# A change to a kernel

A Trainium2 kernel in raw Bass. Each change is traced through the code before it is run; then its result is given, and at the end why.

## The inputs

From the reference program:

~~~python
kernel_name = 'mk_early_fusion_embed_d1_tok_img256_r4_a2ace6'
~~~

The reference program's inputs, by name, type and shape:

~~~text
x: float32 [8, 64, 64, 64]
x_txt: int32 [8, 128]
L0_tok_Wq: float32 [64, 64]
L0_tok_bq: float32 [64]
L0_tok_Wk: float32 [64, 64]
L0_tok_bk: float32 [64]
L0_tok_Wv: float32 [64, 64]
L0_tok_bv: float32 [64]
L0_tok_Wo: float32 [64, 64]
L0_tok_bo: float32 [64]
L0_txt_shared_embedding: float32 [12504, 64]
L0_txt_hash_weights_table: float32 [25000, 2]
L0_attn_Wf: float32 [64, 512]
L0_attn_Uf: float32 [128, 512]
L0_attn_bf: float32 [512]
L0_attn_Wb: float32 [64, 512]
L0_attn_Ub: float32 [128, 512]
L0_attn_bb: float32 [512]
L0_attn_Wd: float32 [256, 512]
L0_attn_Ud: float32 [128, 512]
L0_attn_bd: float32 [512]
L0_attn_Wo: float32 [128, 64]
L0_attn_bo: float32 [64]
L0_ffn_attention_mask: float32 [8, 1, 1, 1024]
L0_ffn_wr: float32 [64, 1]
L0_ffn_br: float32 [1]
L0_ffn_w1: float32 [64, 256]
L0_ffn_b1: float32 [256]
L0_ffn_w2: float32 [256, 64]
L0_ffn_b2: float32 [64]
~~~

## The kernel

This version passes the check below. Parts that the changes do not touch are left out, as marked.

~~~python
from contextlib import ExitStack
import concourse.bass as bass
from concourse import mybir
F32 = mybir.dt.float32
F16 = mybir.dt.float16
BF16 = mybir.dt.bfloat16
I32 = mybir.dt.int32
ALU = mybir.AluOpType
ACT = mybir.ActivationFunctionType
AX = mybir.AxisListType
B, D, W = 8, 64, 64
GS, NH = 8, 8
T_IMG, T_TXT = (W // GS) ** 2, 128
T = T_IMG + T_TXT
# ... lines 15 to 18 left out
TOK = T * B
CH_T = 16
CC = CH_T * B
CHUNKS = T // CH_T
TXT_CHUNKS = T_TXT // CH_T
IMG_CHUNKS = T_IMG // CH_T
HALF = T // 2
KEEP = max(1, int(0.5 * T)) - 1
# ... lines 27 to 32 left out
H_SCALE = 2.0 ** 15
U_SCALE = 2.0 ** 4
X_SCALE = 2.0 ** 12
W_SCALE = H_SCALE * U_SCALE / X_SCALE
SEED_SCALE = 2.0 ** 5
SEED_IDENT = H_SCALE * U_SCALE / SEED_SCALE
Z_ACT = 0.5 / (H_SCALE * U_SCALE)
NEG = -30000.0
ROOT_MAGIC = float(0x5f3759df)
GELU_C, GELU_S = 0.044715, 0.7978845608028654
# ... lines 43 to 65 left out
EARLY = 2
BLOCKS = PAIRS * 4
def build(nc, xg, xt, ids, table, hashw, packa, packb, packc, biasx, maskc, out):
    with ExitStack() as ctx:
        def sb(name, shape, dt=F32):
            return ctx.enter_context(nc.sbuf_tensor(name, shape, dt))
# ... lines 72 to 79 left out
        mk = sb("mk", [2, 640], F16)
# ... lines 81 to 125 left out
        irt, iru, i_three = [sb(n, [128, 1]) for n in ("irt", "iru", "i_three")]
        ett, etu, e_three = [sb(n, [128, TXT_CHUNKS // 2]) for n in ("ett", "etu", "e_three")]
        XK = sb("XK", [128, TOK], F16)
        XC = sb("XC", [128, TOK], F16)
        WK = sb("WK", [128, 2 * 512], F16)
        WC = sb("WC", [128, 2 * 512], F16)
        ident16 = sb("ident16", [128, 128], F16)
        Ua = sb("Ua", [128, 3 * 512], F16)
        Ul = sb("Ul", [128, 3 * 512], F16)
        Wda = sb("Wda", [128, 2 * 512], F16)
        Wdl = sb("Wdl", [128, 2 * 512], F16)
        G = [sb(f"G{d}", [128, 2, 5, B]) for d in range(2)]
        prod = [sb(f"prod{d}", [128, 2, B]) for d in range(2)]
        osc = [sb(f"osc{d}", [128, B]) for d in range(2)]
# ... lines 140 to 145 stand in the diff
        sq = sb("sq", [D, CC])
        cen = sb("cen", [D, CC])
        var, var_nh, rstd, rt, ru, three_half = [sb(n, [128, 1]) for n in ("var", "var_nh", "rstd", "rt", "ru", "three_half")]
        xn = sb("xn", [65, CC])
# ... lines 150 to 156 stand in the diff
        parts = sb("parts", [128, CC])
        ab = sb("ab", [128, CHUNKS * 128])
        wcol = sb("wcol", [HALF, 2 * B])
        beats = [[sb(f"beats{j}{i}", [HALF, HALF * B], BF16) for i in range(2)] for j in range(2)]
        equal = [sb(f"equal{j}", [HALF, HALF * B], BF16) for j in range(2)]
        tie = [sb(f"tie{j}", [HALF, HALF * B], BF16) for j in range(2)]
        ones16 = sb("ones16", [HALF, 2], BF16)
        keep = sb("keep", [128, CHUNKS])
        fin = sb("fin", [128, CHUNKS, D])
        zA, zB, p_small, p_a, p_b, p_x0, p_x1, p_t = [psum(n) for n in (
            "zA", "zB", "p_small", "p_a", "p_b", "p_x0", "p_x1", "p_t")]
        p_x = [p_x0, p_x1]
        s_ca, s_cu, s_ce, s_cd, s_cl, s_cb, s_cc, s_bias, s_mask, s_ids = [sem("s_" + n) for n in (
            "ca", "cu", "ce", "cd", "cl", "cb", "cc", "bias", "mask", "ids")]
        s_xg = [sem(f"s_xg{i}") for i in range(BUFS)]
        s_xt = [sem(f"s_xt{i}") for i in range(BUFS)]
        L = {n: [sem(f"s_{n}{d}") for d in range(2)] for n in (
            "zgfi zo gates ogate prod cell osc tanhc ha hfull hb".split())}
        S = {n: sem("s_" + n) for n in (
            "consts qsum q_mm qm k_mm qk score_mm negmax exp rsum pt_mm pt y_mm yrow yt_mm ys_up ys_down o_mm h1 "
            "m2_mm m2 btok ident16 wk wc ua ul bias_hi bias_lo "
# ... lines 178 to 184 stand in the diff
        AHEAD = STRIPS - 2
        STEADY = range(-3, AHEAD)
        UP, DOWN = slice(0, D), slice(D, 128)
        def after(queue, semaphore, count):
            if count > 0:
                queue.wait_ge(semaphore, count)
        def g_block(ap, n):
            return ap.rearrange("p (n c) -> p n c", n=n)[:, :, 0:128]
        def fio_blocks(ap, n):
            return ap.rearrange("p (n c) -> p n c", n=n)[:, :, 128:512]
        def strip_queries(n):
            return qsum[:, n * 32:n * 32 + 32]
        def txt_cols(tile, rows, j):
            return tile[rows, T_IMG * B + j * 512:T_IMG * B + j * 512 + 512]
        p_cen = p_x1
        ROOTS = slice(TXT_CHUNKS // 2, TXT_CHUNKS + EARLY)
        LATE = range(EARLY, IMG_CHUNKS)
        BESIDE_CHUNKS = 4
        CENTRE_AT = {EARLY: (19, 20), EARLY + 1: (53, 54)}
        SPREAD_AT = {EARLY: (34, 35), EARLY + 1: (67, 68)}
        def decoder_weights(n):
            net, g, half = n // 8, n % 8 // 2, n % 2
            c = slice(g * 128 + half * 64, g * 128 + half * 64 + 64)
            src = A(("Ud", "Wd0", "Wd1")[net])[:, c]
            at = (2 * 512 if net == 0 else (net - 1) * 512) + c.start
            high, low = (Ua, Ul) if net == 0 else (Wda, Wdl)
            return src, high[:, at:at + 64], low[:, at:at + 64], (2.0 if g == 0 else 1.0) * U_SCALE
# ... lines 212 to 219 stand in the diff
            return wcol[:, 8 * j:8 * j + 8].rearrange("p (o b) -> p o b", o=1).broadcast_to([HALF, n, B])
        def tb(ap):
            return ap[:, :].rearrange("p (t b) -> p t b", b=B)
        def earlier(lo, hi):
            return A("before", HALF)[:, lo:hi].rearrange("p (t o) -> p t o", o=1).broadcast_to([HALF, hi - lo, B])
        STORE_CHUNKS = 3
        BEATS = 7
        def store(queue, c):
            k0, k1 = STORE_CHUNKS * c, STORE_CHUNKS * (c + 1)
            queue.wait_ge(S["fin"], k1)
            queue.dma_start(out[k0 * CC:k1 * CC, :].rearrange("(k p) d -> p k d", p=128),
                            fin[:, k0:k1, :]).then_inc(S["out"], 16)
        @block.sync
# ... lines 233 to 268 left out
        def _(pool):
# ... lines 270 to 299 left out
            for k in range(2):
                c = slice(k * B, k * B + B)
                h_(pool.tensor_tensor(hx[:, c], hp[:, c], idf[:, :], ALU.subtract))
                h_(pool.tensor_tensor(hx[:, c], hx[:, c], small[:, :], ALU.mult))
            h_(pool.tensor_tensor(hp[:, :], hp[:, :], hx[:, :], ALU.subtract))
# ... lines 305 to 307 left out
            def gathers(k0, k1, landed):
                for k in reversed(range(k0, k1)):
                    for h in range(2):
                        pool.indirect_dma_start(
                            out=emb[:, h, k, :], out_offset=None, in_=table,
                            in_offset=bass.IndirectOffsetOnAxis(ap=hidx[:, h * B + k:h * B + k + 1], axis=0)
                        ).then_inc(landed, 16)
                    pool.indirect_dma_start(
                        out=hwt[:, k, :], out_offset=None, in_=hashw,
                        in_offset=bass.IndirectOffsetOnAxis(ap=widx[:, k:k + 1], axis=0)
# ... lines 318 to 326 left out
            def text_centred(n, j):
# ... lines 328 to 331 left out
                pool.tensor_tensor(txtn[:, c, :], txt[:, c, :],
                                   tmean[:, c].rearrange("p (b o) -> p b o", o=1).broadcast_to([128, half, D]),
                                   ALU.subtract).then_inc(S["tcen"], 1)
# ... lines 335 to 337 left out
            for d in range(2):
                pool.memset(G[d][:, :, 0:4, :], 0.0).then_inc(L["gates"][d], 1)
                pool.memset(G[d][:, :, 4, :], 0.0).then_inc(L["ogate"][d], 1)
                pool.memset(ha[d][:, :], 0.0).then_inc(L["ha"][d], 1)
                pool.memset(hb[d][:, :], 0.0).then_inc(L["hb"][d], 1)
# ... lines 343 to 366 left out
            pool.tensor_scalar(A("Wo"), A("Wo"), 1.0 / H_SCALE, None, ALU.mult).then_inc(S["small_w"], 1)
# ... lines 368 to 402 left out
            pool.wait_ge(S["equal"], 3)
            pool.tensor_tensor(tb(tie[1]), tb(equal[1]), earlier(0, HALF), ALU.mult).then_inc(S["pool_beats"], 1)
        @block.tensor
        def _(pe):
            def mm(o, l, r, start=True, stop=True):
                return pe.matmul(o, l, r, start=start, stop=stop, skip_group_check=True)
            def query(n):
                pe.wait_ge(S["qsum"], n + 1)
                after(pe, S["qm"], n)
                mm(p_small[:, 0:32], A("wq"), strip_queries(n)).then_inc(S["q_mm"], 1)
            def query_key(n):
                pe.wait_ge(S["qm"], n + 1)
                after(pe, S["qk"], n)
                mm(p_a[:, :], A("wk"), qm[:, :]).then_inc(S["k_mm"], 1)
            def scores(n):
                pe.wait_ge(S["qk"], n + 1)
                after(pe, S["exp"], n)
                mm(p_b[:, :], mk[:, 0:128], mk[:, 128:640], stop=False)
                for j in range(4):
                    for p in range(PAIRS):
                        r = j * PAIRS + p
                        last = mm(p_b[32 * p:32 * p + 32, j * 128:j * 128 + 128], qk[:, 32 * r:32 * r + 32],
# ... lines 425 to 432 left out
            def pixel_sums(n):
# ... lines 434 to 436 left out
                for j in range(4):
                    for p in range(PAIRS):
                        r = j * PAIRS + p
                        last = mm(zA[32 * p:32 * p + 32, j * 128:j * 128 + 128],
# ... lines 441 to 449 left out
            def attn_out(n):
                after(pe, S["h1"], n)
                for e in range(2):
                    mm(zB[0:D, 32 * e:32 * e + 32], A(f"res{e}"), strip_queries(n), start=(e == 0), stop=False)
# ... lines 454 to 457 left out
                for q in range(4):
                    last = mm(zB[0:D, 0:64], M2[:, q * 64:q * 64 + 64], ysb[:, q * 64:q * 64 + 64], start=False)
                last.then_inc(S["o_mm"], 1)
            def last_probs_out(j):
                if j == 0:
                    pe.wait_ge(S["exp"], STRIPS)
                ins = pe.transpose(p_b[:, j * 128:j * 128 + 128], prob[:, j * 128:j * 128 + 128], A("ident"))
                if j == 3:
                    ins.then_inc(S["pt_mm"], 1)
            def last_pixel_sums(j, h):
# ... lines 468 to 471 left out
                for p in range(PAIRS):
                    r = (j * PAIRS + p) * 128 + 64 * h
                    ins = mm(p_b[32 * p:32 * p + 32, j * 128 + 64 * h:j * 128 + 64 * h + 64],
# ... lines 475 to 489 left out
            def late_attn_out(n, k, o):
# ... lines 491 to 496 left out
                if k < 2:
                    mm(o[0:D, 32 * k:32 * k + 32], A(f"res{k}"), strip_queries(n), start=(k == 0), stop=False)
# ... lines 499 to 503 left out
                ins = mm(o[0:D, 0:64], M2[:, q * 64:q * 64 + 64], ysb[:, q * 64:q * 64 + 64], start=False)
                if q == 3:
                    ins.then_inc(S["o_mm"], 1)
            def value_out_weights():
                pe.wait_ge(s_cc, 16)
                for half in range(2):
                    mm(p_x1[half * D:half * D + D, 0:256], Cc("wv"), Cc("woh")[:, half * 256:half * 256 + 256], start=True)
                mm(p_x1[0:D, 256:257], Cc("wo"), Cc("bv"), start=False).then_inc(S["m2_mm"], 1)
            def centre(c0, c1, o):
                mm(o[:, c0 * CC:c1 * CC], Bc("center"), h1T[:, c0 * CC:c1 * CC]).then_inc(S["cen"], 1)
            def variances(c0, c1, o):
                for k in range(c0, c1):
                    last = mm(o[:, k:k + 1], sqT[:, k * CC:k * CC + CC], Bc("mean")[:, 0:1])
                last.then_inc(S["var"], 1)
            def spread_roots(c0, c1, col, o):
                for k in range(c0, c1):
                    last = mm(o[:, k * CC:k * CC + CC], col[:, k - c0:k - c0 + 1].broadcast_to([128, 128]), A("ident"))
                last.then_inc(S["bc_mm"], 1)
            def text_raw(j, m):
# ... lines 523 to 528 left out
                ins = pe.transpose(p_b[0:D, m * 128:m * 128 + 128], txt[:, 4 * j + m, :], A("ident"))
# ... lines 530 to 534 left out
            def keep_clock(n):
                for _ in range(n):
                    mm(p_x0[:, 0:128], A("ident"), A("ident"))
# ... lines 538 to 578 left out
            def beside(hs):
# ... lines 580 to 589 left out
                elif hs in (43, 44):
                    late_attn_out(STRIPS - 1, hs - 43, p_b)
                elif hs in range(47, 51):
                    late_attn_out(STRIPS - 1, hs - 45, p_b)
# ... lines 594 to 606 left out
                for c in LATE:
                    q = c - EARLY
                    if hs in CENTRE_AT[c]:
# ... lines 610 to 616 left out
                        ins = mm(p_t[:, h * 64:h * 64 + 64], Bc("center"), h1T[:, c * CC + h * 64:c * CC + h * 64 + 64])
                        if h == 1:
                            ins.then_inc(S["cen"], 1)
                    elif hs == CENTRE_AT[c][1] + 3:
                        pe.wait_ge(S["sq"], 2 + q)
                        mm(p_t[:, CC:CC + 1], sqT[:, c * CC:c * CC + CC], Bc("mean")[:, 0:1]).then_inc(S["var"], 1)
                    elif hs in SPREAD_AT[c]:
# ... lines 624 to 626 left out
                        ins = mm(p_t[:, 256 + h * 64:320 + h * 64], rcol[:, c:c + 1].broadcast_to([128, 128]),
# ... lines 628 to 636 left out
            def U(part, net, g):
                return part[:, net * 512 + g * 128:net * 512 + g * 128 + 128]
            def z(g, d, par):
                c = par * B if g == 3 else (par * 3 + g) * B
                return (o_bank if g == 3 else z_bank)[d][:, c:c + B]
            def z_pair(g, d):
                bank = o_bank[d][:, 0:2 * B] if g == 3 else z_bank[d][:, 0:6 * B]
# ... lines 644 to 646 left out
            def seed(rows, t):
                pe.wait_ge(L["gates"][0], t + 1)
                for part in range(2):
                    mm(zA[:, 0:24], ident16[:, :], rows(part)[:, 0:24], start=(part == 0))
                pe.wait_ge(L["ogate"][0], t + 1)
                for part in range(2):
                    mm(zB[:, 0:B], ident16[:, :], rows(part)[:, 24:32], start=(part == 0))
            def inputs(d, t, first=False):
                token = t if d == 0 else -t + (T - 2)
                cols = bass.ds(token * B, 2 * B)
                pe.wait_ge(L["gates"][d], t + 1)
                for g in range(4):
                    if g == 3:
                        pe.wait_ge(L["ogate"][d], t + 1)
                    w = slice(d * 512 + g * 128, d * 512 + g * 128 + 128)
                    xk, xc = [x[:, cols].rearrange("p (s b) -> p s b", s=2) for x in (XK, XC)]
                    mm(z_pair(g, d), WK[:, w], xk, start=(g in (0, 3)))
                    last = mm(z_pair(g, d), WC[:, w], xc, start=False)
                    if first and g == 2:
# ... lines 666 to 684 stand in the diff
                    t = c * CH_T + u
                    begin = extra is not None and t == 0
                    if not begin:
                        recur(0, 0, t, u % 2)
                    if u % 2 == 0:
                        inputs(1, t, begin)
                    if extra is not None:
                        extra(2 * CH_T * c + 2 * u)
                    if not begin:
                        recur(1, 1, t, u % 2)
                    if u % 2 == 1 and (ahead or u < CH_T - 1):
                        inputs(0, c * CH_T + (u + 1))
                    if extra is not None:
                        extra(2 * CH_T * c + 2 * u + 1)
# ... lines 699 to 716 left out
            for d in range(2):
                pe.wait_ge(L["ha"][d], T + 1)
                pe.wait_ge(L["hb"][d], T + 1)
            pe.wait_ge(S["ud_hi"], WEIGHT_PIECES)
            pe.wait_ge(S["ud_lo"], WEIGHT_PIECES)
            pe.wait_ge(S["tt_copy"], 2)
            pe.wait_ge(S["small_w"], 5)
            pe.wait_ge(S["ident16"], 1)
            for g in range(4):
                for d in range(2):
                    c = slice(d * 512 + g * 128, d * 512 + g * 128 + 128)
                    for part, state in ((Wda, ha), (Wdl, ha), (Wda, hb)):
                        last = mm(p_t[:, 8 * g:8 * g + 8], part[:, c], state[d][:, :],
                                  start=(g == 0 and d == 0 and part is Wda and state is ha))
            last.then_inc(S["lat"], 1)
# ... lines 732 to 759 stand in the diff
            def dec_body(k, behind, extra={}):
                for u in range(CH_T):
                    seed(lambda part: zcs[part][:, :], k * CH_T + (T + u))
                    if behind:
# ... lines 764 to 770 stand in the diff
                for b in range(B):
                    last = pe.transpose(p_t[0:HALF, 256 + 8 * hf + b:256 + 8 * hf + b + 1], rivals[:, hf, :, b],
                                        A("ident", 1)[:, 0:1])
                last.then_inc(S["wc_mm"], 1)
            dec_body(0, False)
            with pe.Fori(1, CHUNKS - 1) as k:
# ... lines 777 to 783 stand in the diff
            pe.wait_ge(S["ab"], CHUNKS)
            pe.wait_ge(S["beats"], BEATS)
            pe.wait_ge(S["pool_beats"], 1)
            for k in range(CHUNKS):
                ih, c = k // (CHUNKS // 2), (k % (CHUNKS // 2)) * CC
                for m, part in enumerate((beats[0][ih], beats[1][ih], tie[ih])):
                    last = mm(p_small[:, k:k + 1], part[:, c:c + CC], ones16[:, 0:1], start=(k == 0 and m == 0))
            last.then_inc(S["rank"], 1)
        @block.scalar
        def _(act):
            def query_key(n):
                act.wait_ge(S["k_mm"], n + 1)
                after(act, S["score_mm"], n)
                act.copy(qk[:, :], p_a[:, :]).then_inc(S["qk"], 1)
            def exps(n):
# ... lines 799 to 801 left out
                for j in range(4):
                    c = j * 128
                    last = act.activation(prob[:, c:c + 128], p_b[:, c:c + 128], ACT.Exp, bias=negmax[:, j:j + 1],
                                          accum_out=esum[:, n % 2, j:j + 1])
                last.then_inc(S["exp"], 1)
            def probs(n):
                act.wait_ge(S["pt_mm"], n + 1)
                after(act, S["y_mm"], n)
                act.copy(probT[:, :], p_t[:, :]).then_inc(S["pt"], 1)
            def sums(n):
# ... lines 812 to 814 left out
                for j in range(4):
                    last = act.activation(yrow[:, j * 128:j * 128 + 128], zA[:, j * 128:j * 128 + 128], ACT.Copy,
                                          scale=rsum[:, n % 2, j:j + 1])
                last.then_inc(S["yrow"], 1)
            def sums_up(n):
                act.wait_ge(S["yt_mm"], n + 1)
                after(act, S["o_mm"], n)
                for half in range(2):
                    last = act.copy(ysb[half * D:half * D + D, :].rearrange("c (q e n) -> c e q n", q=4, e=2)[:, 0, :, :],
                                    p_x0[UP, :].rearrange("c (n m) -> c m n", m=16)[:, 4 * half:4 * half + 4, :])
                last.then_inc(S["ys_up"], 1)
            def scaled(dst, src, n, scale, done):
                act.activation(g_block(dst, n), g_block(src, n), ACT.Copy, scale=2.0 * scale).then_inc(done, 1)
                act.activation(fio_blocks(dst, n), fio_blocks(src, n), ACT.Copy, scale=scale).then_inc(done, 1)
            def squares(q, c0, c1, o):
                act.wait_ge(S["cen"], q)
                act.activation(sqT[:, c0 * CC:c1 * CC], o[0:D, c0 * CC:c1 * CC], ACT.Square).then_inc(S["sq"], 1)
            def roots(q, c0, c1, o):
                act.wait_ge(S["bc_mm"], q)
                act.copy(spread[:, c0 * CC:c1 * CC], o[:, c0 * CC:c1 * CC]).then_inc(S["spread"], 1)
            def image_high(q, c0, c1):
                act.wait_ge(S["xs"], q)
                act.copy(XK[:, c0 * CC:c1 * CC], xs[:, c0 * CC:c1 * CC]).then_inc(S["xk_img"], 1)
            def sums_part(n, k):
# ... lines 839 to 843 left out
                ins = act.copy(ysb[half * D:half * D + D, :].rearrange("c (q e n) -> c e q n", q=4, e=2)[:, e, :, :],
# ... lines 845 to 849 left out
            def last_exps(j):
# ... lines 851 to 855 left out
                ins = act.activation(prob[:, c:c + 128], p_b[:, c:c + 128], ACT.Exp, bias=negmax[:, j:j + 1],
# ... lines 857 to 859 left out
            def last_probs(j):
# ... lines 861 to 863 left out
                ins = act.copy(probT[:, j * 128:j * 128 + 128], p_b[:, j * 128:j * 128 + 128])
                if j == 3:
                    ins.then_inc(S["pt"], 1)
            def last_sums(j):
# ... lines 868 to 872 left out
                ins = act.activation(yrow[:, j * 128:j * 128 + 128], p_b[:, j * 128:j * 128 + 128], ACT.Copy,
                                     scale=rsum[:, n % 2, j:j + 1])
                if j == 3:
                    ins.then_inc(S["yrow"], 1)
            def decoder_high(n):
                if n == 0:
                    act.wait_ge(s_cd, 16)
                src, high, _, scale = decoder_weights(n)
                act.activation(high, src, ACT.Copy, scale=scale).then_inc(S["ud_hi"], 1)
            act.wait_ge(s_ca, 16)
            act.activation(ident16[:, :], A("ident"), ACT.Copy, scale=SEED_IDENT).then_inc(S["ident16"], 1)
            act.wait_ge(s_bias, 32)
            scaled(WC[DOWN, :], bw[DOWN, :], 2, W_SCALE, S["bias_hi"])
            for i in STEADY:
# ... lines 887 to 892 left out
                if i == -1:
                    act.wait_ge(S["m2_mm"], 1)
                    act.copy(M2[:, :], p_x1[:, 0:256]).then_inc(S["m2"], 1)
# ... lines 896 to 903 left out
                if i == AHEAD - 4:
                    act.wait_ge(s_cu, 16)
                    scaled(Ua[:, 0:1024], ca[:, PA["Uf"][0]:PA["Ub"][1]], 2, U_SCALE, S["ua"])
# ... lines 907 to 911 left out
            act.activation(txt_cols(XK, slice(0, 128), 1), p_t[:, :], ACT.Copy, scale=X_SCALE).then_inc(S["xk_txt"], 1)
# ... lines 913 to 915 left out
            def beside(hs):
# ... lines 917 to 920 left out
                elif hs in range(16, 20):
# ... lines 922 to 924 left out
                    act.activation(txt_sq[:, k, :], txt[:, k, :], ACT.Square, bias=tmean[:, k:k + 1],
# ... lines 926 to 930 left out
                elif hs in range(61, 65):
# ... lines 932 to 934 left out
                    ins = act.activation(txt_cols(XK, slice(0, 128), 0)[:, m * CC:m * CC + CC], p_x1[:, m * CC:m * CC + CC],
                                         ACT.Copy, scale=X_SCALE)
                    if m == 3:
                        ins.then_inc(S["xk_txt"], 1)
                elif hs in (66, 67, 68, 70):
# ... lines 940 to 942 left out
                    ins = act.copy(txt_cols(h1T, UP, 1)[:, m * CC:m * CC + CC], p_b[0:D, m * CC:m * CC + CC])
                    if m == 3:
                        ins.then_inc(S["tt_copy"], 1)
                elif hs in range(78, 82):
# ... lines 947 to 949 left out
                    ins = act.copy(txt_cols(h1T, UP, 0)[:, m * CC:m * CC + CC], p_b[0:D, m * CC:m * CC + CC])
# ... lines 951 to 954 left out
                for c in LATE:
                    q = c - EARLY
                    if hs == CENTRE_AT[c][1] + (0 if q == 0 else 1):
                        act.wait_ge(S["cen"], 2 + q)
                        act.activation(sqT[:, c * CC:c * CC + CC], p_t[0:D, 0:CC], ACT.Square).then_inc(S["sq"], 1)
                    elif hs == SPREAD_AT[c][1] + 1:
                        act.wait_ge(S["bc_mm"], 2 + q)
                        act.copy(spread[:, c * CC:c * CC + CC], p_t[:, 256:256 + CC]).then_inc(S["spread"], 1)
                    elif hs in range(SPREAD_AT[c][1] + 4, SPREAD_AT[c][1] + 6):
                        h = hs - SPREAD_AT[c][1] - 4
                        if h == 0:
                            act.wait_ge(S["xs"], 2 + q)
                        at = c * CC + h * 64
# ... lines 968 to 982 stand in the diff
                        step(d, c * CH_T + u, u % 2, u % 2)
                        if extra is not None:
                            extra(2 * CH_T * c + 2 * u + d)
            for c in range(BESIDE_CHUNKS):
                enc_body(c, beside)
# ... lines 988 to 1018 stand in the diff
        @block.vector
        def _(v):
            def group_sums(n):
                v.wait_ge(s_xg[n % BUFS], 16 * (n // BUFS + 1))
                for g in range(2):
                    last = v.tensor_reduce(
                        strip_queries(n).rearrange("q (r g) -> q r g", g=2)[:, :, g],
                        X[:, n % BUFS, :].rearrange("q (r w h) -> q r w h", r=BLOCKS, h=16)[:, :, :, GS * g:GS * g + GS],
                        AX.XY, ALU.add)
                last.then_inc(S["qsum"], 1)
            def query(n):
                v.wait_ge(S["q_mm"], n + 1)
                after(v, S["k_mm"], n)
# ... lines 1032 to 1035 left out
            def maxima(n):
                v.wait_ge(S["score_mm"], n + 1)
                after(v, S["exp"], n)
                v.tensor_reduce(negmax[:, :], p_b[:, :].rearrange("p (j m) -> p j m", j=4), AX.X, ALU.max,
# ... lines 1040 to 1129 left out
            def image_low(q, c):
                if c.start % CC == 0:
                    v.wait_ge(S["xk_img"], q)
                return v.tensor_tensor(XK[DOWN, c], xs[DOWN, c], XK[DOWN, c], ALU.subtract)
            def text_low(k, h0, h1, o):
                at, m = (IMG_CHUNKS + k) * CC, k % 4 * CC
                if h0 == 0:
                    v.wait_ge(S["xk_txt"], 1 if k >= 4 else 2)
                v.scalar_tensor_tensor(XK[DOWN, at + h0:at + h1], o[DOWN, m + h0:m + h1], X_SCALE, XK[DOWN, at + h0:at + h1],
                                       ALU.mult, ALU.subtract)
# ... lines 1140 to 1148 left out
            def decoder_low(n):
                v.wait_ge(S["ud_hi"], n + 1)
                src, high, low, scale = decoder_weights(n)
                v.scalar_tensor_tensor(low, src, scale, high, ALU.mult, ALU.subtract).then_inc(S["ud_lo"], 1)
            def lows(dst, src, high, n, scale, done):
                v.scalar_tensor_tensor(g_block(dst, n), g_block(src, n), 2.0 * scale, g_block(high, n), ALU.mult,
                                       ALU.subtract).then_inc(done, 1)
                v.scalar_tensor_tensor(fio_blocks(dst, n), fio_blocks(src, n), scale, fio_blocks(high, n), ALU.mult,
                                       ALU.subtract).then_inc(done, 1)
# ... lines 1158 to 1161 left out
            for i in STEADY:
# ... lines 1163 to 1170 left out
                if i == AHEAD - 3:
                    v.wait_ge(S["ua"], 2)
                    lows(Ul[:, 0:1024], ca[:, PA["Uf"][0]:PA["Ub"][1]], Ua[:, 0:1024], 2, U_SCALE, S["ul"])
# ... lines 1174 to 1206 left out
            def beside(hs):
# ... lines 1208 to 1238 left out
                elif hs in (50, 51):
                    tokens_part(STRIPS - 1, hs - 50, p_b)
# ... lines 1241 to 1244 left out
                for c in LATE:
                    q, var_at, at = c - EARLY, CENTRE_AT[c][1] + 3, SPREAD_AT[c][1]
                    if hs in range(var_at, var_at + 4):
                        late_root(c, hs - var_at)
                    elif hs in (at + 2, at + 3):
                        h = hs - at - 2
                        ins = normalised(2 + q, slice(c * CC + 64 * h, c * CC + 64 * h + 64), p_t[:, 64 * h:64 * h + 64])
                        if h == 1:
                            ins.then_inc(S["xs"], 1)
                    elif hs == at + 4:
                        image_ones(2 + q, c)
                    elif hs in (at + 6, at + 7):
                        h = hs - at - 6
                        ins = image_low(2 + q, slice(c * CC + 64 * h, c * CC + 64 * h + 64))
                        if h == 1:
                            ins.then_inc(S["x_img"], 1)
            def products(d, t, par):
                v.wait_ge(L["gates"][d], t + 2)
                v.scalar_tensor_tensor(prod[d][:, :, :], G[d][:, par, 2:4, :], 1.0, G[d][:, par, 0:2, :], ALU.add,
                                       ALU.mult).then_inc(L["prod"][d], 1)
            def cell(d, t, par):
# ... lines 1266 to 1274 stand in the diff
                v.wait_ge(L["osc"][d], t + 1)
                v.tensor_tensor(ha[d][:, :], osc[d][:, :], tc[d], ALU.mult).then_inc(L["ha"][d], 1)
                v.tensor_tensor(h_out, osc[d][:, :], tc[d], ALU.mult).then_inc(L["hfull"][d], 1)
# ... lines 1278 to 1283 stand in the diff
                    state_high(0, t, H[0][:, :])
                    products(1, t, par)
                    state_low(0, t, H[0][:, :])
                    cell(1, t, par)
                    scaled_o(1, t, par)
                    if extra is not None:
                        extra(2 * CH_T * c + 2 * u)
                    state_high(1, t, H[1][:, :])
                    if ahead or u < CH_T - 1:
                        products(0, c * CH_T + (u + 1), 1 - par)
                    state_low(1, t, H[1][:, :])
                    if ahead or u < CH_T - 1:
                        cell(0, c * CH_T + (u + 1), 1 - par)
                        scaled_o(0, c * CH_T + (u + 1), 1 - par)
                    if extra is not None:
                        extra(2 * CH_T * c + 2 * u + 1)
            products(0, 0, 0)
            cell(0, 0, 0)
            scaled_o(0, 0, 0)
            for c in range(BESIDE_CHUNKS):
                enc_body(c, True, beside)
            with v.Fori(BESIDE_CHUNKS, CHUNKS - 1) as c:
                enc_body(c, True)
            enc_body(CHUNKS - 1, False)
            v.wait_ge(S["lat"], 1)
            v.scalar_tensor_tensor(zc[:, :].rearrange("p (g b) -> p g b", g=4), p_t[:, 0:32].rearrange("p (g b) -> p g b", g=4),
                                   SEED_SCALE / (H_SCALE * U_SCALE),
# ... lines 1311 to 1319 stand in the diff
            def mlp(u, k):
                if u == 0:
# ... lines 1322 to 1328 stand in the diff
                    v.wait_ge(S["varp"], 2 * k + 1)
                    v.tensor_scalar(ru[:, :].bitcast(I32), var[:, :].bitcast(I32), 1, None,
                                    ALU.logical_shift_right).then_inc(S["varp"], 1)
# ... lines 1332 to 1354 stand in the diff
                                           wrow[D:128, bass.ds(k * CC, CC)], ALU.add, ALU.mult).then_inc(S["bt"], 1)
            def dec_body(k, behind, extra=None):
                for u in range(CH_T):
# ... lines 1358 to 1366 stand in the diff
                        v.tensor_copy(hist[:, 0:B], H[0][:, :]).then_inc(S["first_h"], 1)
                    if extra is not None:
                        extra(u)
            def rival_columns(hf):
                v.wait_ge(S["wc_mm"], hf + 1)
                v.tensor_copy(wcol[:, 8 * hf:8 * hf + 8], p_t[0:HALF, 256 + 8 * hf:256 + 8 * hf + 8]).then_inc(S["wcol"], 1)
            def compare(dst, i, j, op, lo=0, hi=HALF):
                return v.tensor_tensor(tb(dst)[:, lo:hi, :], own(i)[:, lo:hi, :],
                                       rival(j, hi - lo), op)
            def ties(j, lo=0, hi=HALF):
                return v.tensor_tensor(tb(tie[j])[:, lo:hi, :], tb(equal[j])[:, lo:hi, :], earlier(lo, hi), ALU.mult)
            def first_half_ranks(u):
                mid = HALF // 2
                if u == 4:
                    rival_columns(0)
                elif u == 5:
                    v.wait_ge(S["wcol"], 1)
                    compare(equal[0], 0, 0, ALU.is_equal, 0, mid).then_inc(S["equal"], 1)
                elif u == 10:
                    compare(equal[0], 0, 0, ALU.is_equal, mid, HALF).then_inc(S["equal"], 1)
                elif u in (12, 13):
                    h = u - 12
                    compare(beats[0][0], 0, 0, ALU.is_lt, mid * h, mid * (h + 1)).then_inc(S["beats"], 1)
                elif u in (14, 15):
                    h = u - 14
                    v.wait_ge(S["equal"], 2)
                    ties(0, mid * h, mid * (h + 1)).then_inc(S["beats"], 1)
            dec_body(0, False)
            with v.Fori(1, CHUNKS - 1) as k:
                dec_body(k, True)
# ... lines 1397 to 1403 stand in the diff
            compare(beats[0][1], 1, 0, ALU.is_le).then_inc(S["beats"], 1)
            compare(beats[1][1], 1, 1, ALU.is_lt).then_inc(S["beats"], 1)
            compare(beats[1][0], 0, 1, ALU.is_lt).then_inc(S["beats"], 1)
            v.wait_ge(S["rank"], 1)
            v.tensor_scalar(keep[:, :], p_small[:, 0:CHUNKS], KEEP - 0.5, None, ALU.is_lt).then_inc(S["keep"], 1)
            v.wait_ge(S["keep"], 1)
            abv = ab[:, :].rearrange("p (k s d) -> p k s d", k=CHUNKS, s=2)
            for k in range(CHUNKS):
                v.scalar_tensor_tensor(fin[:, k, :], abv[:, k, 1, :], keep[:, k:k + 1], abv[:, k, 0, :], ALU.mult,
                                       ALU.add).then_inc(S["fin"], 1)
def kernel(**inputs):
    import numpy as np
    import concourse.bacc as bacc
# ... lines 1417 to 1438 left out
    put("wq", diagonal(inp["L0_tok_Wq"].T))
# ... lines 1440 to 1443 left out
    wo = np.asarray(inp["L0_tok_Wo"].T, f)
# ... lines 1445 to 1462 left out
    for n in "fbd":
        put("U" + n, gates(inp["L0_attn_U" + n]))
# ... lines 1465 to 1467 left out
    put("bd", gates(inp["L0_attn_bd"][None]).reshape(4, HID).T)
# ... lines 1469 to 1482 left out
    arrays = {
        "xg": np.ascontiguousarray(x.transpose(3, 1, 2, 5, 0, 4, 6)).reshape(STRIPS, 128, BLOCKS * 128),
        "xt": np.ascontiguousarray(x.transpose(3, 4, 6, 5, 0, 1, 2)).reshape(STRIPS, 128, BLOCKS * 128),
        "ids": np.ascontiguousarray(inp["x_txt"].T.reshape(TXT_CHUNKS, CC).T),
# ... lines 1487 to 1495 left out
    got = r.results[0]["out"].reshape(T, B, D)
    return np.ascontiguousarray(got.transpose(1, 0, 2))
~~~

## The check

Each version is built for the chip and then run in the instruction-level simulator with its race detector on. The run must end, and the outputs must be finite and agree with the reference within bounds. A version can fail by a data race, a semaphore race, a deadlock, NaN or inf, wrong values, a read of memory that it has not written, or a refusal by the build. The simulator fills memory that was never written with NaN and refuses most reads of bytes that still belong to an earlier tile.

## Change 1, to the kernel above

~~~diff
--- before.py
+++ after.py
@@ -140,6 +140,8 @@
         H = [sb(f"H{d}", [128, B]) for d in range(2)]
         ha = [sb(f"ha{d}", [128, B], F16) for d in range(2)]
         hb = [sb(f"hb{d}", [128, B], F16) for d in range(2)]
+        dec_sub = sb("dec_sub", [128, 3 * B], F16)
+        dec_out = sb("dec_out", [128, 3 * B], F16)
         zc = sb("zc", [128, 32])
         zcs = [sb(f"zcs{p}", [128, 32], F16) for p in range(2)]
         hist = sb("hist", [128, CC])
@@ -150,7 +152,6 @@
         h2 = sb("h2", [D, CC])
         wrow = sb("wrow", [128, TOK])
         usq = sb("usq", [128, 256])
-        uin = sb("uin", [128, 256])
         uin2 = sb("uin2", [128, 256])
         uth = sb("uth", [128, 256])
         ug = sb("ug", [128, 256])
@@ -178,7 +179,7 @@
             "cen sq var root bc_mm xs xk_img x_img xk_txt x_txt hash hidx gath_late gath_early txt tt_mm tt_copy small_w memset "
             "tmul tsum tmean tcen tsq tssq tvar tnewton txtn tn_mm spread first_h ud_hi ud_lo lat zc zcs "
             "iseed inewton eseed enewton esq f_mm h2 fcen fsq cenc fvar varp vseed newton fbc xn "
-            "r_mm wrow u_mm usq uin uin2 uth ug y2_mm bt at ab_mm ab wc_mm wcol equal beats pool_beats rank keep fin out"
+            "r_mm wrow u_mm usq uin2 uth ug y2_mm bt at ab_mm ab wc_mm wcol equal beats pool_beats rank keep fin out"
         ).split()}
         block = ctx.enter_context(nc.Block())
         TEXT_NEWTON = 12
@@ -212,8 +213,13 @@
         WEIGHT_PIECES = 24
         HIGH_AT, LOW_AT = 84, 90
         tc = [p_x0[:, B * (1 + d):B * (2 + d)] for d in range(2)]
+        dec_mul = p_x[0][:, 2 * B:5 * B]
         z_bank = (zA, p_a)
         o_bank = (zB, p_small)
+        def third(ap, k):
+            return ap.rearrange("p (b k) -> p b k", k=3)[:, :, k]
+        dec_o, dec_tc = third(dec_mul, 1), third(dec_mul, 2)
+        dec_ha, dec_hb = third(dec_sub[:, :], 2), third(dec_out[:, :], 2)
         def own(i):
             return wrow[0:HALF, i * HALF * B:(i + 1) * HALF * B].rearrange("p (t b) -> p t b", b=B)
         def rival(j, n):
@@ -666,19 +672,21 @@
                         last.then_inc(L["zgfi"][d], 1)
                     elif first and g == 3:
                         last.then_inc(L["zo"][d], 1)
-            def recur(d, net, t, par):
+            def recur(d, net, t, par, h_high=None, h_low=None):
                 def high(g):
                     for part in (Ua, Ul):
-                        mm(z(g, d, par), U(part, net, g), ha[d][:, :], start=False)
+                        mm(z(g, d, par), U(part, net, g), ha[d][:, :] if h_high is None else h_high, start=False)
                 def low(g):
-                    return mm(z(g, d, par), U(Ua, net, g), hb[d][:, :], start=False)
+                    return mm(z(g, d, par), U(Ua, net, g), hb[d][:, :] if h_low is None else h_low, start=False)
                 pe.wait_ge(L["ha"][d], t + 1)
-                for g in range(4):
+                for g in range(4 if h_high is None else 3):
                     high(g)
                 pe.wait_ge(L["hb"][d], t + 1)
                 for g in range(3):
                     last = low(g)
                 last.then_inc(L["zgfi"][d], 1)
+                if h_high is not None:
+                    high(3)
                 low(3).then_inc(L["zo"][d], 1)
             def enc_body(c, ahead, extra=None):
                 for u in range(CH_T):
@@ -732,28 +740,29 @@
             pe.wait_ge(S["zcs"], 2)
             def mlp(u, k):
                 if u == 1:
+                    pe.wait_ge(L["hfull"][0], CH_T * k + (T + CH_T))
                     mm(p_t[0:D, 0:CC], A("Wo"), hist[:, :]).then_inc(S["f_mm"], 1)
                 elif u == 2:
                     pe.wait_ge(S["h2"], k + 1)
                     mm(p_small[:, 0:CC], Bc("center"), h2[:, :]).then_inc(S["fcen"], 1)
-                elif u == 3:
+                elif u == 4:
                     pe.wait_ge(S["fsq"], k + 1)
                     mm(p_a[:, 0:1], sq[:, :], Bc("mean")[:, 0:1]).then_inc(S["fvar"], 1)
-                elif u == 6:
+                elif u == 7:
                     pe.wait_ge(S["newton"], 12 * k + 12)
                     mm(p_a[:, CC:2 * CC], rstd[:, :].broadcast_to([128, 128]), A("ident")).then_inc(S["fbc"], 1)
-                elif u in (7, 8):
-                    h = u - 7
+                elif u in (8, 9):
+                    h = u - 8
                     pe.wait_ge(S["xn"], k + 1)
                     mm(p_b[:, h * 128:h * 128 + 128], Bc("w1", 65)[:, h * 128:h * 128 + 128], xn[:, :]).then_inc(S["u_mm"], 1)
-                elif u == 9:
+                elif u == 10:
                     mm(p_a[:, 256:256 + CC], Bc("wr", 65), xn[:, :]).then_inc(S["r_mm"], 1)
-                elif u == 11:
+                elif u == 13:
                     pe.wait_ge(S["ug"], k + 1)
                     mm(p_x1[:, 0:CC], A("w2a"), ug[:, 0:128], stop=False)
-                elif u == 12:
+                elif u == 14:
                     mm(p_x1[:, 0:CC], A("w2b"), ug[:, 128:256], start=False).then_inc(S["y2_mm"], 1)
-                elif u == 13:
+                elif u == CH_T:
                     pe.wait_ge(S["bt"], k + 1)
                     pe.wait_ge(S["at"], k + 1)
                     pe.transpose(p_x1[:, CC:2 * CC], parts[:, :], A("ident")).then_inc(S["ab_mm"], 1)
@@ -764,7 +773,9 @@
                         mlp(u, k - 1)
                     if u in extra:
                         extra[u]()
-                    recur(0, 2, k * CH_T + (T + u), 0)
+                    recur(0, 2, k * CH_T + (T + u), 0, dec_ha, dec_hb)
+                if behind:
+                    mlp(CH_T, k - 1)
             rivals = wrow[0:1, :].rearrange("p (h t b) -> p h t b", h=2, b=B)
             def rival_weights(hf):
                 pe.wait_ge(S["wrow"], CHUNKS // 2 * (hf + 1))
@@ -777,7 +788,7 @@
                 dec_body(k, True)
             dec_body(CHUNKS - 1, True, {4: lambda: rival_weights(0)})
             pe.wait_ge(L["hb"][0], 2 * T + 1)
-            for u in range(CH_T):
+            for u in range(CH_T + 1):
                 mlp(u, CHUNKS - 1)
                 if u == 10:
                     rival_weights(1)
@@ -968,15 +979,15 @@
                         ins = act.copy(XK[:, at:at + 64], xs[:, at:at + 64])
                         if h == 1:
                             ins.then_inc(S["xk_img"], 1)
-            def step(d, t, par, zp):
+            def step(d, t, par, zp, out=None):
                 act.wait_ge(L["zgfi"][d], t + 1)
                 act.activation(G[d][:, par, 1:4, :], z_bank[d][:, zp * 3 * B:(zp + 1) * 3 * B].rearrange("p (g b) -> p g b", g=3),
                                ACT.Tanh, scale=Z_ACT).then_inc(L["gates"][d], 1)
                 act.wait_ge(L["zo"][d], t + 1)
-                act.activation(G[d][:, par, 4, :], o_bank[d][:, zp * B:(zp + 1) * B], ACT.Tanh,
+                act.activation(G[d][:, par, 4, :] if out is None else dec_o, o_bank[d][:, zp * B:(zp + 1) * B], ACT.Tanh,
                                scale=Z_ACT).then_inc(L["ogate"][d], 1)
                 act.wait_ge(L["cell"][d], t + 1)
-                act.activation(tc[d], G[d][:, 1 - par, 0, :], ACT.Tanh, scale=0.5).then_inc(L["tanhc"][d], 1)
+                act.activation(tc[d] if out is None else out, G[d][:, 1 - par, 0, :], ACT.Tanh, scale=0.5).then_inc(L["tanhc"][d], 1)
             def enc_body(c, extra=None):
                 for u in range(CH_T):
                     for d in range(2):
@@ -988,31 +999,31 @@
             with act.Fori(BESIDE_CHUNKS, CHUNKS) as c:
                 enc_body(c)
             def mlp(u, k):
-                if u == 1:
+                if u == 2:
                     act.wait_ge(S["fcen"], k + 1)
                     act.activation(sq[:, :], p_small[0:D, 0:CC], ACT.Square).then_inc(S["fsq"], 1)
                     act.copy(cen[:, :], p_small[0:D, 0:CC]).then_inc(S["cenc"], 1)
-                elif u == 7:
+                elif u == 9:
                     act.wait_ge(S["u_mm"], 2 * k + 2)
-                    act.activation(usq[:, :], p_b[:, 0:256], ACT.Square).then_inc(S["usq"], 1)
-                elif u == 8:
-                    act.wait_ge(S["r_mm"], k + 1)
-                    act.copy(wrow[:, bass.ds(k * CC, CC)], p_a[:, 256:256 + CC]).then_inc(S["wrow"], 1)
-                elif u == 9:
+                    act.activation(usq[:, :], p_b[:, 0:256], ACT.Square, scale=GELU_C ** 0.5).then_inc(S["usq"], 1)
+                elif u == 11:
                     act.wait_ge(S["uin2"], k + 1)
                     act.activation(uth[:, :], uin2[:, :], ACT.Tanh, scale=GELU_S).then_inc(S["uth"], 1)
                 elif u == 12:
+                    act.wait_ge(S["r_mm"], k + 1)
+                    act.copy(wrow[:, bass.ds(k * CC, CC)], p_a[:, 256:256 + CC]).then_inc(S["wrow"], 1)
+                elif u == 15:
                     act.wait_ge(S["ab_mm"], k + 1)
                     act.copy(ab[:, bass.ds(k * 128, 128)], p_x1[:, CC:2 * CC]).then_inc(S["ab"], 1)
             def dec_body(k, behind):
                 for u in range(CH_T):
-                    step(0, k * CH_T + (T + u), u % 2, 0)
+                    step(0, k * CH_T + (T + u), u % 2, 0, dec_tc)
                     if behind:
                         mlp(u, k - 1)
             dec_body(0, False)
             with act.Fori(1, CHUNKS) as k:
                 dec_body(k, True)
-            for u in range(CH_T):
+            for u in (2, 9, 12, 11, 15):
                 mlp(u, CHUNKS - 1)
             store(act, 1)
             store(act, 3)
@@ -1266,9 +1277,9 @@
                 v.wait_ge(L["prod"][d], t + 1)
                 v.scalar_tensor_tensor(G[d][:, 1 - par, 0, :], prod[d][:, 0, :], 0.5, prod[d][:, 1, :], ALU.mult,
                                        ALU.add).then_inc(L["cell"][d], 1)
-            def scaled_o(d, t, par):
+            def scaled_o(d, t, par, o=None):
                 v.wait_ge(L["ogate"][d], t + 2)
-                v.tensor_scalar(osc[d][:, :], G[d][:, par, 4, :], 1.0, 0.5 * H_SCALE, ALU.add,
+                v.tensor_scalar(osc[d][:, :], G[d][:, par, 4, :] if o is None else o, 1.0, 0.5 * H_SCALE, ALU.add,
                                 ALU.mult).then_inc(L["osc"][d], 1)
             def state_high(d, t, h_out):
                 v.wait_ge(L["tanhc"][d], t + 1)
@@ -1278,6 +1289,14 @@
             def state_low(d, t, h_out):
                 v.wait_ge(L["hfull"][d], t + 1)
                 v.tensor_tensor(hb[d][:, :], h_out, ha[d][:, :], ALU.subtract).then_inc(L["hb"][d], 1)
+            def decoder_state(t):
+                v.wait_ge(L["tanhc"][0], t + 1)
+                v.wait_ge(L["osc"][0], t + 1)
+                v.tensor_tensor(dec_ha, osc[0][:, :], dec_tc, ALU.mult).then_inc(L["ha"][0], 1)
+                v.wait_ge(L["ha"][0], t + 2)
+                v.tensor_tensor_scan(dec_out[:, :], dec_mul, dec_sub[:, :], 0.0, ALU.mult, ALU.subtract).then_inc(L["hb"][0], 1)
+            def decoder_full(h_out):
+                v.tensor_tensor(h_out, osc[0][:, :], dec_tc, ALU.mult).then_inc(L["hfull"][0], 1)
             def enc_body(c, ahead, extra=None):
                 for u in range(CH_T):
                     t, par = c * CH_T + u, u % 2
@@ -1311,9 +1330,12 @@
                                    A("bd").rearrange("p (g o) -> p g o", o=1).broadcast_to([128, 4, B]), ALU.mult,
                                    ALU.add).then_inc(S["zc"], 1)
             v.memset(G[0][:, 0, 0, :], 0.0).then_inc(S["zc"], 1)
-            v.memset(ha[0][:, :], 0.0).then_inc(S["zc"], 1)
-            v.memset(hb[0][:, :], 0.0).then_inc(S["zc"], 1)
-            v.wait_ge(S["zc"], 4)
+            v.memset(dec_ha, 0.0).then_inc(S["zc"], 1)
+            v.memset(dec_out[:, :], 0.0).then_inc(S["zc"], 1)
+            v.memset(third(dec_sub[:, :], 0), -0.5 * H_SCALE).then_inc(S["zc"], 1)
+            v.memset(third(dec_sub[:, :], 1), -0.5 * H_SCALE).then_inc(S["zc"], 1)
+            v.memset(dec_mul, 0.0).then_inc(S["zc"], 1)
+            v.wait_ge(S["zc"], 7)
             v.tensor_copy(zcs[0][:, :], zc[:, :]).then_inc(S["zcs"], 1)
             v.wait_ge(S["zcs"], 1)
             v.tensor_tensor(zcs[1][:, :], zc[:, :], zcs[0][:, :], ALU.subtract).then_inc(S["zcs"], 1)
@@ -1322,7 +1344,7 @@
                     v.wait_ge(S["f_mm"], k + 1)
                     v.scalar_tensor_tensor(h2[:, :], p_t[0:D, 0:CC], Bc("boA"), h1T[:, bass.ds(k * CC, CC)], ALU.add,
                                            ALU.add).then_inc(S["h2"], 1)
-                elif u == 2:
+                elif u == 3:
                     v.wait_ge(S["fvar"], k + 1)
                     v.tensor_scalar(var[:, :], p_a[:, 0:1], EPS, None, ALU.add).then_inc(S["varp"], 1)
                     v.tensor_scalar(var_nh[:, :], p_a[:, 0:1], EPS, -0.5, ALU.add, ALU.mult)
@@ -1332,23 +1354,20 @@
                     v.wait_ge(S["varp"], 2 * k + 2)
                     v.tensor_scalar(rstd[:, :].bitcast(I32), ru[:, :].bitcast(I32), -1.0, ROOT_MAGIC, ALU.mult,
                                     ALU.add).then_inc(S["vseed"], 1)
-                elif u == 5:
+                elif u == 6:
                     v.wait_ge(S["fbc"], k + 1)
                     v.wait_ge(S["cenc"], k + 1)
                     v.tensor_tensor(xn[0:D, :], p_a[0:D, CC:2 * CC], cen[:, :], ALU.mult).then_inc(S["xn"], 1)
-                elif u == 6:
+                elif u == 7:
                     v.wait_ge(S["xn"], k + 1)
                     v.tensor_tensor(parts[0:D, :], h2[:, :], xn[0:D, :], ALU.add).then_inc(S["at"], 1)
-                elif u == 7:
+                elif u == 10:
                     v.wait_ge(S["usq"], k + 1)
-                    v.tensor_scalar(uin[:, :], usq[:, :], GELU_C, 1.0, ALU.mult, ALU.add).then_inc(S["uin"], 1)
-                elif u == 8:
-                    v.wait_ge(S["uin"], k + 1)
-                    v.tensor_tensor(uin2[:, :], uin[:, :], p_b[:, 0:256], ALU.mult).then_inc(S["uin2"], 1)
-                elif u == 9:
+                    v.scalar_tensor_tensor(uin2[:, :], usq[:, :], 1.0, p_b[:, 0:256], ALU.add, ALU.mult).then_inc(S["uin2"], 1)
+                elif u == 11:
                     v.wait_ge(S["uth"], k + 1)
                     v.scalar_tensor_tensor(ug[:, :], uth[:, :], 1.0, p_b[:, 0:256], ALU.add, ALU.mult).then_inc(S["ug"], 1)
-                elif u == 11:
+                elif u == 14:
                     v.wait_ge(S["y2_mm"], k + 1)
                     v.wait_ge(S["wrow"], k + 1)
                     v.scalar_tensor_tensor(parts[D:128, :], p_x1[D:128, 0:CC], A("b2")[D:128, :],
@@ -1358,9 +1377,9 @@
                     t, h_out = k * CH_T + (T + u), H[0][:, :] if u == 0 else hist[:, u * B:u * B + B]
                     products(0, t, u % 2)
                     cell(0, t, u % 2)
-                    scaled_o(0, t, u % 2)
-                    state_high(0, t, h_out)
-                    state_low(0, t, h_out)
+                    scaled_o(0, t, u % 2, dec_o)
+                    decoder_state(t)
+                    decoder_full(h_out)
                     if behind:
                         mlp(u, k - 1)
                     if u == 1:
@@ -1397,7 +1416,7 @@
             dec_body(CHUNKS - 1, True, first_half_ranks)
             for u in range(CH_T):
                 mlp(u, CHUNKS - 1)
-                if u == 9:
+                if u == 11:
                     rival_columns(1)
                     v.wait_ge(S["wcol"], 2)
                     compare(equal[1], 1, 1, ALU.is_equal).then_inc(S["equal"], 1)
~~~

### Trace

1. Hunks in order.
 - Adds `dec_sub`, `dec_out` (SBUF, [128, 24] F16). Drops `uin` and its semaphore.
 - Adds `dec_mul` = `p_x0` columns 16:40, with `dec_o`, `dec_tc` as thirds 1 and 2, and `dec_ha`, `dec_hb` as thirds 2 of the F16 tiles.
 - `recur` takes state operands and moves the o gate's `high(3)` behind the `hb` wait.
 - PE `mlp` slots move, with a new `hfull` wait. The transpose goes to slot `CH_T`.
 - ACT `step` writes `dec_o` and `dec_tc`. ACT `mlp` slots move, `usq` gets a scale, and the tail order is (2, 9, 12, 11, 15).
 - DVE: `scaled_o` reads `dec_o`; `decoder_state` and `decoder_full` replace the state pair; memsets and `zc` 7; `mlp` slots move; `rival_columns(1)` moves to u 11.

2. Are the new tiles written before they are read? The `zc` increments are the zc formula, G, `dec_ha`, `dec_out`, two thirds of `dec_sub`, and `dec_mul`. That is 7, matching the wait. `zcs` follows and PE waits `zcs` 2, so step T reads zeros through `dec_ha` and `dec_hb`. `dec_mul` overlaps the old `tc[1]` (columns 16:24). PE waited `hb[1]` at T+1 before `lat`, which follows `hfull[1]` and its `tc[1]` reads. Closed.

3. Does the scan compute `hb`? Third 0: 0·state − (−16384) = 16384. Third 1: o·16384 + 16384, the value of `osc`. Third 2: tc·osc − ha, which is `hb`. The next b starts with multiplier 0. The largest F16 value is 32768, which is finite. One operand is in PSUM and one in SBUF, within the one-PSUM-input limit. The arithmetic closes.

4. Are the counts right? `ha` stands at T+1 after the encoder. At t = T the write raises it to T+2 = t+2, which the scan waits for. `hb` ends at 2T+1, as the PE tail waits. `hfull` has no memset increment: T after the encoder and T+16(k+1) after decoder chunk k, exactly `CH_T * k + (T + CH_T)`. Closed.

5. Can `dec_ha` be overwritten while PE reads it? PE's `high(3)` reads it before the `zo` increment. ACT waits `zo` before the tanh of the cell, and DVE waits `tanhc` before writing `dec_ha` again. The same chain covers `dec_out`. Can ACT's `dec_o` for t+1 overwrite bytes the scan of t reads? ACT waits `zo(t+1)`, PE reaches that only after `hb(t)`, and the scan raises `hb(t)`. Bytes are safe.

6. Do the moved slots deadlock? PE runs `mlp(u)` before `recur(u)`; ACT and DVE run it after their step. PE reaches slot u+1 on gates of step u, so ACT or DVE slot u may need PE slot u+1.
 - f_mm PE 1 → h2 DVE 0; fcen PE 2 → ACT 2; fvar PE 4 → DVE 3.
 - fbc PE 7 → xn DVE 6 → u_mm PE 8, 9 → usq ACT 9 → uin2 DVE 10 → uth ACT 11 → ug DVE 11 → PE 13, 14.
 - r_mm PE 10 → wrow ACT 12; bt DVE 14 → PE 16 → ACT 15.
 Each need is met. The increments of `newton` are not in printed lines; PE's wait for 12k+12 is unchanged.

7. Tail: PE slot 10 issues r_mm, then `rival_weights(1)` needs all `wrow`. ACT runs 12 before 11, so `wrow` is raised without needing DVE. DVE slot 11 then gets `uth`, and `wc_mm` follows. PE's tail reaches slot 16 and ACT's last entry 15 takes `ab_mm`. No cycle.

8. Is gelu intact? (√C·u)² = C·u², and (C·u²+1)·u is the former `uin2`. Closed. The `hist` copy at u = 1 reads `H[0]` from u = 0's `decoder_full`; the waits on the later `prod` and `ha` of step 1 come after it on the DVE FIFO, so it has completed.

9. Do ACT and DVE meet in bank `p_x0`? It now holds both o and tanh(c). ACT issues
 `act.activation(... dec_o ...).then_inc(L["ogate"][d], 1)`, then `act.wait_ge(L["cell"][d], t + 1)`, then the write of `dec_tc`.
 DVE issues `cell(0, t, ...)`, raising `cell` to t+1, then `v.wait_ge(L["ogate"][d], t + 2)`, then `tensor_scalar` reading `dec_o`.
 At t = 192: ACT's `dec_tc` write needs `cell` ≥ 193, and DVE's `dec_o` read needs `ogate` ≥ 194. The read comes after the `cell` increment; the write waits for nothing that the read raises. The read's own increment is `osc`, which ACT never awaits. Conversely, the read does not await `tanhc`; that wait is later, in `decoder_state`.

10. Does timing or byte position save it? The bytes differ (thirds 1 and 2), but both accesses span all 128 partitions of one bank. The Trainium skill's PSUM page says that two engines on one bank and quadrant at once raise `PSUM_COLLISION`, even at disjoint columns. If `ogate` lands before `cell`, both accesses are released by the cell's completion, nearly together. If it lands later, both follow the o tanh on ACT. They overlap in every decoder step.

11. Did the earlier arrangement have this pair? o lay in `G[d][:, par, 4, :]`, in SBUF, and only tanh(c) was in `p_x0`. In the encoder, ACT's `tc[1]` write waits `cell(1)`, issued after `state_low(0)`, which waits `hfull[0]`, so even the two `tc` halves were ordered by bank. The new o placement removes that separation.

12. A second pair: `decoder_full(t)` reads `dec_tc` after the scan raised `hb(t)`. ACT's `dec_o` write for t+1 depends on `hb(t)`, not `hfull(t)`. That is unordered on the same bank too, though the PE chain makes actual overlap less likely.

13. Weighing: values, counts, initial writes and slot order all hold. The bank pair of step 9 is unordered from the first decoder step on every schedule. The remaining doubt is whether the detector judges disjoint columns of one bank. The forecast is a PSUM bank conflict between ACT's `dec_tc` write and DVE's `dec_o` read.

Verdict before the run: it fails with a data race (chance of passing: 27 in 100).

### Result

The version failed with a data race.

~~~text
PsumBankConflict: PSUM bank conflict (core 0): Activation WRITE(p_x0) and the earlier DVE READ(p_x0) both use PSUM bank 5, partitions 0-31, and nothing orders them: the earlier instruction is DVE instruction #2489 and engine Activation is only synchronized with DVE instructions through #2488.
Prior Instruction I-10315 : DVE TensorScalarPtr wait:S[s_ogate0]>=194 out=[dt.float32@osc0_set:[[8, 128], [1, 8]]] in=[dt.float32@p_x0_set+17:[[512, 128], [3, 8]], 1, 16384] op0=AluOpType.add reverse0=False op1=AluOpType.mult reverse1=False apply_transpose=False is_tensor_scalar_addr=False is_scalar_tensor_tensor=False is_tensor_tensor_scan=False negate_second_output=False  update:S[s_osc0]++1
Current Instruction I-7354 : ACT Activation wait:S[s_cell0]>=193 out=[dt.float32@p_x0_set+18:[[512, 128], [3, 8]]] in=[dt.float32@G0_set+40:[[80, 128], [1, 8]], 0, 0.5, 0] func=ActivationFunctionType.Tanh  update:S[s_tanhc0]++1
~~~

## Trying a fix

Step 9 found this fault: ACT I-7354 writes `dec_tc` after `cell0` 193, while DVE #2489, I-10315, reads `dec_o` after `ogate0` 194. ACT must await that read's `osc`. Step 12's pair is the same slip and needs `hfull` before the next `dec_o` write.

~~~diff
--- before.py
+++ after.py
@@ -985,7 +985,11 @@
                                ACT.Tanh, scale=Z_ACT).then_inc(L["gates"][d], 1)
                 act.wait_ge(L["zo"][d], t + 1)
+                if out is not None:
+                    act.wait_ge(L["hfull"][d], t)
                 act.activation(G[d][:, par, 4, :] if out is None else dec_o, o_bank[d][:, zp * B:(zp + 1) * B], ACT.Tanh,
                                scale=Z_ACT).then_inc(L["ogate"][d], 1)
                 act.wait_ge(L["cell"][d], t + 1)
+                if out is not None:
+                    act.wait_ge(L["osc"][d], t + 1)
                 act.activation(tc[d] if out is None else out, G[d][:, 1 - par, 0, :], ACT.Tanh, scale=0.5).then_inc(L["tanhc"][d], 1)
             def enc_body(c, extra=None):
~~~

At step t, `osc` reaches t+1 after the `dec_o` read, and `hfull` reaches t after the previous `decoder_full`; both start without a memset increment. Each is raised ahead of anything on DVE that needs the waiting ACT write, so no cycle appears. The decoder's later `mlp` slots have not yet run under the detector, so a hidden fault there is the main remaining risk. Chance of passing: 83 in 100.

The patched version passed the check.

The run passed, and the `osc` wait is what orders the pair of step 9. The patch was never run without its `hfull` wait, so the need for that wait rests on the code; the patched version was not run on a chip. The patch is a cure and keeps `dec_o` in `p_x0`. Each wait removes an overlap that the waits of change 1 left possible and that the bank rule forbids. For the second pair, PE could instead await `hfull` before it raises `zo`; that was not run.

## Why change 1 failed

The rule comes from the message and from the Trainium skill's PSUM page: two engines must be ordered per bank and 32-partition quadrant, even at disjoint columns. Before the change `scaled_o` read `G[d][:, par, 4, :]`, in SBUF.

A chip would be harmed when the two overlap: that page reports status 1004 and mostly wrong data for colliding reads. How often they overlap here is not run.

The trace in hindsight. Step 9 decided it; step 11 names the SBUF placement that protected the earlier kernel. Step 10's "They overlap in every decoder step" is a timing guess that no run shows; the message proves only missing order. Step 6 leaves the `newton` increments to unprinted lines. The first result settles the doubt in step 13: the detector does object to disjoint columns of one bank. The second pair, in step 12, is real by the code, though no message reports it; the patched version closes it with the `hfull` wait.

To carry over. When a change moves an operand from SBUF into a PSUM bank that another engine uses, check the order of every cross-engine pair on that bank that shares a 32-partition quadrant, at disjoint columns too. A semaphore raised by the instruction just before the read does not cover the read.
